# A change to a kernel

A Trainium2 kernel in Tile for eight cores. Each change is traced through the code before it is run; then its result is given, and at the end why.

## The inputs

From the reference program:

~~~python
kernel_name = 'mk_flamingo_gated_d1_seqx_r2_b7317b'
~~~

The reference program's inputs, by name, type and shape, before any split over the cores:

~~~text
x: bfloat16 [16, 224, 512]
ctx_1024: bfloat16 [16, 750, 512]
ctxb_2048x32: bfloat16 [16, 750, 32]
g_xattn: bfloat16 [1]
g_ffn: bfloat16 [1]
L0_xattn_Wq: bfloat16 [512, 512]
L0_xattn_bq: bfloat16 [512]
L0_xattn_Wk: bfloat16 [512, 512]
L0_xattn_bk: bfloat16 [512]
L0_xattn_Wv: bfloat16 [512, 512]
L0_xattn_bv: bfloat16 [512]
L0_xattn_Wo: bfloat16 [512, 512]
L0_xattn_bo: bfloat16 [512]
L0_ffn_router_w: bfloat16 [512, 16]
L0_ffn_wg_r: bfloat16 [16, 512, 128]
L0_ffn_wu_r: bfloat16 [16, 512, 128]
L0_ffn_wd_r: bfloat16 [16, 128, 512]
L0_ffn_wg_s: bfloat16 [2, 512, 256]
L0_ffn_wu_s: bfloat16 [2, 512, 256]
L0_ffn_wd_s: bfloat16 [2, 256, 512]
~~~

## The kernel

This version passes the check below. Parts that the changes do not touch are left out, as marked.

~~~python
import concourse.bass as bass
import concourse.tile as tile
from concourse import mybir
from concourse.masks import make_identity
F32 = mybir.dt.float32
F16 = mybir.dt.float16
BF16 = mybir.dt.bfloat16
I32 = mybir.dt.int32
U32 = mybir.dt.uint32
ALU = mybir.AluOpType
ACT = mybir.ActivationFunctionType
AX = mybir.AxisListType
SCALE = 1.0 / 32.0 ** 0.5
SAFE = 64.0
SAFE2 = (SAFE / SCALE) ** 2
NE = 16
KP = 125
def input_shard_spec():
    b = ("core_a", "core_b", "hbm")
    return {
        "x": (b, None, None),
        "ctx_1024": (b, None, None),
        "ctxb_2048x32": (b, None, None),
    }
def rstd_newton(nc, pool, var, rstd, shape, tag):
    v = pool.tile(shape, F32, name="nv" + tag)
    yi = pool.tile(shape, I32, name="nyi" + tag)
    a = pool.tile(shape, F32, name="na" + tag)
    y = pool.tile(shape, F32, name="ny" + tag)
# ... lines 30 to 38 left out
PB = 10
WARM = 9
TS = 64
TSH = 6
NV = 6
NT = NE + NV
NS = NT * TS
NC = NS // 128
NG = (NT + 3) // 4
def kernel(tc, ins, outs):
# ... lines 49 to 53 left out
    with es:
        cp = es.enter_context(tc.sbuf_pool(name="const", bufs=1))
        wk = es.enter_context(tc.sbuf_pool(name="work", bufs=2))
        es2 = ExitStack()
        ap_ = es2.enter_context(tc.sbuf_pool(name="attn", bufs=1))
        dp = es.enter_context(tc.tile_pool(name="dram", bufs=1, space=bass.MemoryType.DRAM))
        pp = es.enter_context(tc.psum_pool(name="psA", bufs=1))
        x_sb = ap_.tile([112, 4, 512], BF16, name="x_sb")
        en_sb = ap_.tile([KP, 12, 32], BF16, name="en_sb")
        bt = cp.tile([12, 128], BF16, name="bt")
        bo_bc = ap_.tile([112, 512], BF16, name="bo_bc")
        g_sb = cp.tile([128, 2], BF16, name="g_sb")
        wq = ap_.tile([128, 4, 512], BF16, name="wq")
        wkk = ap_.tile([128, 4, 512], BF16, name="wkk")
        wv = ap_.tile([128, 4, 512], BF16, name="wv")
        wo = cp.tile([128, 4, 512], BF16, name="wo")
        rw = cp.tile([128, 4, 16], BF16, name="rw")
        wgs = cp.tile([128, 2, 4, 256], BF16, name="wgs")
        wus = cp.tile([128, 2, 4, 256], BF16, name="wus")
        wds = cp.tile([128, 4, 512], BF16, name="wds")
        wgr = cp.tile([128, 16, 4, 128], BF16, name="wgr")
        wur = cp.tile([128, 16, 4, 128], BF16, name="wur")
        wdr = cp.tile([128, 16, 512], BF16, name="wdr")
        def ctx_tile(b):
            return ap_.tile([KP, 6, 512], BF16, name="ctx_sb", tag="ctx")
        def load_ctx(b, t):
            for h in range(2):
                nc.sync.dma_start(out=t[:, 3 * h : 3 * h + 3, :], in_=ctx[b].rearrange("(p k) d -> p k d", k=6)[:, 3 * h : 3 * h + 3, :])
        def load_x(b):
            nc.sync.dma_start(out=x_sb[:, 2 * b : 2 * b + 2, :], in_=x[b].rearrange("(i p) d -> p i d", p=112))
        ctx_sb = [ctx_tile(0), None]
        def load_en(b):
            nc.sync.dma_start(out=en_sb[:, b * 6 : b * 6 + 6, :], in_=en[b].rearrange("(p k) d -> p k d", k=6))
# ... lines 87 to 112 left out
        wz = cp.tile([128, 128], BF16, name="wz")
        nc.vector.memset(wz[:], 0.0)
        idf = cp.tile([128, 128], F32, name="idf")
        make_identity(nc, idf[:])
        idb = cp.tile([128, 128], BF16, name="idb")
        idh = cp.tile([128, 128], F16, name="idh")
        ones_b = cp.tile([128, 32], BF16, name="ones_b")
        nc.vector.memset(ones_b[:], 1.0)
        ones_f = cp.tile([2, 128], F32, name="ones_f")
        nc.vector.memset(ones_f[:], 1.0)
        hm = cp.tile([128, 4], BF16, name="hm")
# ... lines 124 to 126 left out
        hmf = cp.tile([128, 4], F32, name="hmf")
        nc.vector.tensor_copy(hmf[:], hm[:])
        io_ri = cp.tile([112, 112], I32, name="io_ri")
        nc.gpsimd.iota(io_ri[:], pattern=[[1, 112]], base=0, channel_multiplier=0)
        io_ci = cp.tile([112, 1], I32, name="io_ci")
        nc.gpsimd.iota(io_ci[:], pattern=[[0, 1]], base=0, channel_multiplier=1)
        io_r = cp.tile([112, 112], F32, name="io_r")
        io_c = cp.tile([112, 1], F32, name="io_c")
        tri = cp.tile([112, 112], BF16, name="tri")
        onesm = cp.tile([112, 112], BF16, name="onesm")
        u64 = cp.tile([16, 16], BF16, name="u64")
        u1 = cp.tile([16, 16], BF16, name="u1")
        def route_consts():
            nc.vector.tensor_copy(io_r[:], io_ri[:])
            nc.vector.tensor_copy(io_c[:], io_ci[:])
            nc.vector.memset(onesm[:], 1.0)
            nc.vector.tensor_scalar(tri[:], io_r[:], io_c[:], None, op0=ALU.is_gt)
            nc.vector.tensor_scalar(u64[:], io_r[0:16, 0:16], io_c[0:16], float(TS), op0=ALU.is_gt, op1=ALU.mult)
            nc.vector.tensor_scalar(u1[:], io_r[0:16, 0:16], io_c[0:16], None, op0=ALU.is_ge)
        tg = cp.tile([128, 2], F32, name="tg")
        xnT = ap_.tile([128, 4, 448], F16, name="xnT")
        qT = ap_.tile([128, 4, 448], F16, name="qT")
        kT = ap_.tile([128, 4, 2, 6, 128], F16, name="kT")
        v_sb = ap_.tile([KP, 12, 512], BF16, name="v_sb")
        oT = cp.tile([128, 4, 448], F16, name="oT")
        gate_bc = ap_.tile([128, 2, 750], F16, name="gate_bc")
        bs = ap_.tile([112, 512], F32, name="bs")
        xb = cp.tile([112, 4, 512], F32, name="xb")
        x2 = xb
        xn2T = cp.tile([128, 4, 448], F16, name="xn2T")
        bcol = cp.tile([128, 12], F32, name="bcol")
        flag_i = cp.tile([1, 1], I32, name="flag_i")
        xs_d = [dp.tile([NS, 512], F16, name=f"xs_d{b}") for b in range(1)]
        y_d = [dp.tile([NS, 512], BF16, name=f"y_d{b}") for b in range(1)]
        posu = [cp.tile([112, 4], U32, name=f"posu{b}") for b in range(1)]
        expi = [cp.tile([1, NV], I32, name=f"expi{b}") for b in range(1)]
        w2s = cp.tile([112, 2, 2], F32, name="w2s")
        combT_d = dp.tile([16, 224], F16, name="combT_d")
        comb1 = [None]
        zt = ap_.tile([128, 512], F16, name="zt")
        nc.gpsimd.memset(zt[:], 0.0)
        mx = cp.tile([128, 12], F32, name="mx")
# ... lines 169 to 171 left out
        def mmt(shape, dt, name):
            return pp.tile(shape, dt, name=name, tag="mm", bufs=2)
        def sct():
            return pp.tile([128, 2, 512], F32, name="sc", tag="sc", bufs=3)
        def scv(shape, dt, name):
            return pp.tile(shape, dt, name=name, tag="sc", bufs=3)
        gh = wk.tile([KP, 12], F32, name="gh", bufs=1)
        def gate1(b):
            bb = slice(b * 6, b * 6 + 6)
            es_ = wk.tile([KP, 6], F32, name="es_")
            em = wk.tile([KP, 1], F32, name="em")
            nc.vector.tensor_reduce(es_[:], en_sb[:, bb, :], axis=AX.X, op=ALU.add, apply_absolute_value=True)
            nc.vector.tensor_reduce(em[:], es_[:], axis=AX.X, op=ALU.max)
            return es_, em
        def gate1t(em):
            emt = mmt([1, KP], F32, "emt")
            nc.tensor.transpose(emt[:], em[:], idf[0:KP, 0:KP])
            return emt
        def gate2(b, es_, emt):
            em1 = wk.tile([1, 1], F32, name="em1")
            nc.vector.tensor_reduce(em1[:], emt[:], axis=AX.X, op=ALU.max)
            nc.vector.tensor_scalar(em1[:], em1[:], 32e-8, None, op0=ALU.add)
            nc.vector.reciprocal(em1[:], em1[:])
            emb = mmt([KP, 1], F32, "emb")
            nc.tensor.matmul(emb[:], lhsT=ones_f[0:1, 0:KP], rhs=em1[:], start=True, stop=True)
            gt = wk.tile([KP, 6], F32, name="gt")
            nc.vector.tensor_scalar(gt[:], es_[:], emb[:], 0.1, op0=ALU.mult, op1=ALU.is_gt)
            nc.vector.tensor_scalar(gh[:, b * 6 : b * 6 + 6], gt[:], 0.9, 0.1, op0=ALU.mult, op1=ALU.add)
            gw = ap_.tile([KP, 6, 128], F16, name="gw", tag="gw")
            nc.gpsimd.tensor_copy(gw[:], gh[:, b * 6 : b * 6 + 6].unsqueeze(2).to_broadcast([KP, 6, 128]))
            return gw
        def gate3(b, gw):
            for c in range(2):
                gp = mmt([128, 3, KP], F32, "gp")
                for j in range(3):
                    nc.tensor.matmul(gp[:, j, :], lhsT=gw[:, c * 3 + j, :], rhs=idh[0:KP, 0:KP], start=True, stop=True)
                nc.scalar.activation(gate_bc[:, b, c * 375 : c * 375 + 375], gp[:].rearrange("p a c -> p (a c)"), ACT.Copy)
        def ln1a(b):
            mv = wk.tile([112, 2, 2], F32, name="mv", bufs=1)
            for i in range(2):
                st = wk.tile([112, 6], F32, name="st")
                nc.vector.bn_stats(st[:], x_sb[:, 2 * b + i, :])
                nc.vector.bn_aggr(mv[:, i, :], st[:])
            return mv
        def ln1b(b, mv):
            rs = wk.tile([112, 2, 1], F32, name="rs", bufs=1)
            rstd_newton(nc, wk, mv[:, :, 1:2], rs[:], [112, 2, 1], "1")
            xns = []
            for i in range(2):
                xn = wk.tile([112, 512], F16, name="xn")
                nc.vector.tensor_scalar(xn[:], x_sb[:, 2 * b + i, :], mv[:, i, 0:1], rs[:, i, :], op0=ALU.subtract, op1=ALU.mult)
                xns.append(xn)
            return xns
        def ln1_t(b, xns):
            for i in range(2):
                t = 2 * b + i
                tp = mmt([128, 4, 112], F16, "tp")
                for k in range(4):
                    nc.tensor.transpose(tp[:, k, :], xns[i][:].rearrange("p (a k) -> p k a", k=4)[:, k, :], idh[0:112, 0:112])
                nc.scalar.activation(xnT[:, :, t * 112 : t * 112 + 112], tp[:], ACT.Copy)
        def qproj(b):
            for d2 in range(2):
                qp = mmt([128, 2, 224], F32, "qp")
                for j in range(2):
                    for k in range(4):
                        d = d2 * 2 + j
                        nc.tensor.matmul(qp[:, j, :], lhsT=wq[:, k, d * 128 : d * 128 + 128], rhs=xnT[:, k, b * 224 : b * 224 + 224], start=(k == 0), stop=(k == 3))
                for j in range(2):
                    d = d2 * 2 + j
                    nc.vector.tensor_scalar(qT[:, d, b * 224 : b * 224 + 224], qp[:, j, :], bcol[:, d : d + 1], None, op0=ALU.add)
        ctxT = {}
        def ctx_transpose(b, kts):
            if b not in ctxT:
                ctxT[b] = ap_.tile([128, 4, 750], BF16, name="ctxT", tag="ctxT")
            for kt in kts:
                tp = mmt([128, 4, 128], BF16, "tpc")
                for k in range(4):
                    nc.tensor.transpose(tp[:, k, 0:KP], ctx_sb[b][:, kt, :].rearrange("p (a k) -> p k a", k=4)[:, k, :], idb[0:KP, 0:KP])
                dst = ctxT[b][:, :, kt * KP : kt * KP + KP]
                if b == 0 and kt not in (3, 4):
                    nc.scalar.activation(dst, tp[:, :, 0:KP], ACT.Copy)
                else:
                    nc.vector.tensor_copy(dst, tp[:, :, 0:KP])
# ... lines 255 to 267 left out
        def vproj(b, kts):
            for kt in kts:
                vp = mmt([KP, 512], F32, "vp")
                for k in range(4):
                    nc.tensor.matmul(vp[:], lhsT=ctxT[b][:, k, kt * KP : kt * KP + KP], rhs=wv[:, k, :], start=(k == 0), stop=(k == 3))
                if kt == kts[-1]:
                    nc.scalar.activation(v_sb[:, b * 6 + kt, :], vp[:], ACT.Copy)
                else:
                    nc.vector.tensor_copy(v_sb[:, b * 6 + kt, :], vp[:])
        pt = {}
        def scores(b, d, half):
            units = [(0, 0), (0, 1), (1, 0)] if half == 0 else [(1, 1), (2, 0), (2, 1)]
            scs = [sct() for _ in units]
            def mm(u, kk, hh):
                kp_, hp = units[u]
                h, kt = hp * 2 + hh, kp_ * 2 + kk
                nc.tensor.matmul(
                    scs[u][:, hh, kk * 224 : kk * 224 + 224],
                    lhsT=kT[32 * h : 32 * h + 32, d, b, kt, :], rhs=qT[32 * h : 32 * h + 32, d, b * 224 : b * 224 + 224],
                    start=True, stop=True,
                )
            for kk in range(2):
                for u in range(2):
                    for hh in range(2):
                        mm(u, kk, hh)
            for kk in range(2):
                for hh in range(2):
                    mm(2, kk, hh)
            for u, (kp_, hp) in enumerate(units):
                p = ap_.tile([128, 2, 448], BF16, name="p", tag="p", bufs=PB)
                nc.scalar.activation(p[:], scs[u][:, :, 0:448], ACT.Exp, scale=SCALE)
                pt[(b, d, kp_, hp)] = p
            if (b, d) == (1, 3):
                return
            hp = half
            ps = ap_.tile([128, 2, 448], BF16, name="ps", tag="ps", bufs=4)
            nc.gpsimd.tensor_tensor(ps[:], pt[(b, d, 0, hp)][:], pt[(b, d, 1, hp)][:], op=ALU.add)
            pt[(b, d, hp)] = ps
        def pv(b, d):
            acc = mmt([128, 2, 224], F32, "acc")
            def val(kts, hs):
                for kt in kts:
                    for h in hs:
                        p = pt[(b, d, kt // 2, h // 2)]
                        nc.tensor.matmul(
                            acc[32 * h : 32 * h + 32, 0, :], lhsT=v_sb[:, b * 6 + kt, d * 128 + h * 32 : d * 128 + h * 32 + 32],
                            rhs=p[0:KP, h % 2, (kt % 2) * 224 : (kt % 2) * 224 + 224],
                            start=(kt == 0), stop=(kt == 5), skip_group_check=True, tile_position=(0, 32 * h),
                        )
            def den(src, hs, last):
                for kk in range(2):
                    for h in hs:
                        p = pt[(b, d, h // 2)] if src == 3 else pt[(b, d, src, h // 2)]
                        nc.tensor.matmul(
                            acc[32 * h : 32 * h + 32, 1, :], lhsT=ones_b[0:KP, :], rhs=p[0:KP, h % 2, kk * 224 : kk * 224 + 224],
                            start=False, stop=(last and kk == 1), skip_group_check=True, tile_position=(0, 32 * h),
                        )
            if (b, d) == (1, 3):
                val(range(4), range(4))
                den(0, range(4), False)
                den(1, range(4), False)
                val((4, 5), (0, 1))
                den(2, (0, 1), True)
                den(2, (2, 3), True)
                val((4, 5), (2, 3))
            else:
                val(range(6), range(4))
                den(2, range(4), False)
                den(3, range(4), True)
            r = wk.tile([128, 224], F32, name="r")
            nc.scalar.activation(r[:], acc[:, 1, :], ACT.Ln)
            nc.scalar.activation(r[:], r[:], ACT.Exp, scale=-1.0)
            nc.vector.tensor_tensor(oT[:, d, b * 224 : b * 224 + 224], acc[:, 0, :], r[:], op=ALU.mult)
        def norms_sq(b):
            qs = ap_.tile([128, 4, 224], BF16, name="qsq")
            nc.gpsimd.tensor_tensor(qs[:], qT[:, :, b * 224 : b * 224 + 224], qT[:, :, b * 224 : b * 224 + 224], op=ALU.mult)
            return qs
        ksqs = {}
        def ksq_(b, d):
            ks = ap_.tile([128, 6, 128], BF16, name="ksq", bufs=3)
            nc.gpsimd.tensor_tensor(ks[:], kT[:, d, b], kT[:, d, b], op=ALU.mult)
            ksqs[(b, d)] = ks
        def norms(b, ds, qs=None):
            nk = mmt([128, 20, 4], F32, "nk")
            for i, d in enumerate(ds):
                for j in range(6):
                    nc.tensor.matmul(nk[:, i * 6 + j, :], lhsT=ksqs[(b, d)][:, j, :], rhs=hm[:], start=True, stop=True)
            if qs is not None:
                for d in range(4):
                    for i in range(2):
                        nc.tensor.matmul(nk[0:112, 12 + d * 2 + i, :], lhsT=qs[:, d, i * 112 : i * 112 + 112], rhs=hm[:], start=True, stop=True)
                nc.vector.tensor_reduce(mx[0:112, b : b + 1], nk[0:112, 12:20, :].rearrange("p a b -> p (a b)"), axis=AX.X, op=ALU.max)
            nc.vector.tensor_reduce(mx[:, 4 + 2 * b + ds[0] // 2 : 5 + 2 * b + ds[0] // 2], nk[:, 0:12, :].rearrange("p a b -> p (a b)"), axis=AX.X, op=ALU.max)
        def bound():
            m1 = wk.tile([128, 2], F32, name="m1", bufs=1)
# ... lines 363 to 367 left out
            m2 = wk.tile([1, 2], F32, name="m2", bufs=1)
            nc.vector.tensor_reduce(m2[:], mxt[:], axis=AX.X, op=ALU.max)
            m3 = wk.tile([1, 1], F32, name="m3", bufs=1)
# ... lines 371 to 373 left out
        bvw = ap_.tile([128, 4, 112], BF16, name="bvw")
        def bias_pre():
            for d in range(4):
                nc.gpsimd.tensor_copy(bvw[:, d, :], bcol[:, 8 + d : 9 + d].to_broadcast([128, 112]))
        def bias_out():
            bp = mmt([112, 512], F32, "bp")
            for d in range(4):
                nc.tensor.matmul(bp[:], lhsT=bvw[:, d, :], rhs=wo[:, d, :], start=(d == 0), stop=(d == 3))
            nc.vector.tensor_tensor(bs[:], bp[:], bo_bc[:], op=ALU.add)
            nc.vector.tensor_scalar(bs[:], bs[:], tg[0:112, 0:1], None, op0=ALU.mult)
        def set_xb(ts):
            for t in ts:
                nc.gpsimd.tensor_tensor(xb[:, t, :], x_sb[:, t, :], bs[:], op=ALU.add)
        def oproj(b, mv2, psf):
            for i in range(2):
                t = b * 2 + i
                op2 = psf([112, 512], F32, "op2")
                for d in range(4):
                    nc.tensor.matmul(op2[:], lhsT=oT[:, d, t * 112 : t * 112 + 112], rhs=wo[:, d, :], start=(d == 0), stop=(d == 3))
                nc.vector.scalar_tensor_tensor(x2[:, t, :], in0=op2[:], scalar=tg[0:112, 0:1], in1=xb[:, t, :], op0=ALU.mult, op1=ALU.add)
                st2 = wk.tile([112, 6], F32, name="st2")
                nc.vector.bn_stats(st2[:], x2[:, t, :])
                nc.vector.bn_aggr(mv2[:, i, :], st2[:])
        def ln2(b, psf):
            mv2 = wk.tile([112, 2, 2], F32, name="mv2")
            rs2 = wk.tile([112, 2, 1], F32, name="rs2")
            oproj(b, mv2, psf)
            rstd_newton(nc, wk, mv2[:, :, 1:2], rs2[:], [112, 2, 1], "2")
            xns = []
            for i in range(2):
                t = b * 2 + i
                xn = wk.tile([112, 512], F16, name="xn2", bufs=4)
                nc.vector.tensor_scalar(xn[:], x2[:, t, :], mv2[:, i, 0:1], rs2[:, i, :], op0=ALU.subtract, op1=ALU.mult)
                xns.append(xn)
            return xns
        def ln2_t(b, xns, psf, act):
            for i in range(2):
                t = b * 2 + i
                tp = psf([128, 4, 112], F16, "tp2")
                for k in range(4):
                    nc.tensor.transpose(tp[:, k, :], xns[i][:].rearrange("p (a k) -> p k a", k=4)[:, k, :], idh[0:112, 0:112])
                if act:
                    nc.scalar.activation(xn2T[:, :, t * 112 : t * 112 + 112], tp[:], ACT.Copy)
                else:
                    nc.vector.tensor_copy(xn2T[:, :, t * 112 : t * 112 + 112], tp[:])
        def router(b, psf):
            lp = psf([112, 2, 16], F32, "lp")
            for i in range(2):
                t = b * 2 + i
                for k in range(4):
                    nc.tensor.matmul(lp[:, i, :], lhsT=xn2T[:, k, t * 112 : t * 112 + 112], rhs=rw[:, k, :], start=(k == 0), stop=(k == 3))
            lg = wk.tile([112, 2, 16], F32, name="lg")
            nc.vector.tensor_copy(lg[:], lp[:])
            t8 = wk.tile([112, 2, 8], F32, name="t8")
            i8 = wk.tile([112, 2, 8], U32, name="i8")
            nm2 = wk.tile([112, 2, 1], F32, name="nm2")
            ee = wk.tile([112, 2, 16], F32, name="ee")
            zz = wk.tile([112, 2], F32, name="zz")
            e2 = wk.tile([112, 2, 2], F32, name="e2")
            for i in range(2):
                nc.vector.max(t8[:, i, :], lg[:, i, :])
                nc.vector.max_index(i8[:, i, :], t8[:, i, :], lg[:, i, :])
            nc.vector.tensor_scalar(nm2[:], t8[:, :, 0:1], -1.0, None, op0=ALU.mult)
            for i in range(2):
                nc.scalar.activation(ee[:, i, :], lg[:, i, :], ACT.Exp, bias=nm2[:, i, :], accum_out=zz[:, i : i + 1])
                nc.scalar.activation(e2[:, i, :], t8[:, i, 0:2], ACT.Exp, bias=nm2[:, i, :])
            sm = wk.tile([112, 2], F32, name="sm2")
            nc.vector.tensor_reduce(sm[:], e2[:], axis=AX.X, op=ALU.add)
            nc.vector.scalar_tensor_tensor(sm[:], in0=zz[:], scalar=1e-9, in1=sm[:], op0=ALU.mult, op1=ALU.add)
            nc.vector.reciprocal(sm[:], sm[:])
            fi = wk.tile([112, 2, 2], F32, name="fi")
            nc.vector.tensor_copy(fi[:], i8[:, :, 0:2])
            if b == 1:
                w2 = wk.tile([112, 2, 2], F32, name="w2")
                nc.vector.tensor_tensor(w2[:], e2[:], sm[:].unsqueeze(2).to_broadcast([112, 2, 2]), op=ALU.mult)
                comb = wk.tile([112, 2, 16], F32, name="comb")
                c2 = wk.tile([112, 2, 16], F32, name="c2")
                for i in range(2):
                    nc.vector.tensor_scalar(comb[:, i, :], io_r[:, 0:16], fi[:, i, 0:1], w2[:, i, 0:1], op0=ALU.is_equal, op1=ALU.mult)
                    nc.vector.tensor_scalar(c2[:, i, :], io_r[:, 0:16], fi[:, i, 1:2], w2[:, i, 1:2], op0=ALU.is_equal, op1=ALU.mult)
                nc.vector.tensor_tensor(comb[:], comb[:], c2[:], op=ALU.add)
                return comb
            nc.vector.scalar_tensor_tensor(
                w2s[:], in0=e2[:], scalar=tg[0:112, 1:2], in1=sm[:].unsqueeze(2).to_broadcast([112, 2, 2]), op0=ALU.mult, op1=ALU.mult
            )
            oh = wk.tile([112, 2, 2, 16], BF16, name="oh")
            nc.vector.tensor_tensor(
                oh[:].rearrange("p i k e -> p (i k) e"), io_r[:, 0:16].unsqueeze(1).to_broadcast([112, 4, 16]),
                fi[:].rearrange("p i k -> p (i k)").unsqueeze(2).to_broadcast([112, 4, 16]), op=ALU.is_equal,
            )
            m = wk.tile([112, 2, 16], BF16, name="m")
            nc.vector.tensor_tensor(m[:], oh[:, :, 0, :], oh[:, :, 1, :], op=ALU.add)
            return oh, m, fi
        def route2(b, m, psf):
            ct = psf([16, 112], F32, "ct")
            for i in range(2):
                nc.tensor.matmul(ct[:], lhsT=m[:, i, :], rhs=onesm[:], start=(i == 0), stop=(i == 1))
            ti = wk.tile([16, 112], I32, name="ti")
            nc.vector.tensor_scalar(ti[:], ct[:], float(TS - 1), None, op0=ALU.add)
            nc.vector.tensor_scalar(ti[:], ti[:], TSH, None, op0=ALU.logical_shift_right)
            tT = wk.tile([16, 112], BF16, name="tT")
            nc.vector.tensor_scalar(tT[:], ti[:], -1.0, 0.0, op0=ALU.add, op1=ALU.max)
            return tT
        def route3(b, oh, m, fi, tT, xns, psf):
            pr = psf([112, 4, 16], F32, "pr")
            nc.tensor.matmul(pr[:, 0, :], lhsT=tri[:], rhs=m[:, 0, :], start=True, stop=True)
            nc.tensor.matmul(pr[:, 1, :], lhsT=tri[:], rhs=m[:, 1, :], start=True, stop=False)
            nc.tensor.matmul(pr[:, 1, :], lhsT=onesm[:], rhs=m[:, 0, :], start=False, stop=True)
            nc.tensor.matmul(pr[:, 2, :], lhsT=tT[:], rhs=u64[:], start=True, stop=True)
            nc.tensor.matmul(pr[:, 3, :], lhsT=tT[:], rhs=u1[:], start=True, stop=True)
            tmp = wk.tile([112, 2, 2, 2, 16], F32, name="tmp")
            for k in range(2):
                nc.vector.tensor_tensor(tmp[:, 0, :, k, :], oh[:, :, k, :], pr[:, 0:2, :], op=ALU.mult)
            nc.vector.tensor_tensor(
                tmp[:, 1].rearrange("p i k e -> p (i k) e"), oh[:].rearrange("p i k e -> p (i k) e"), pr[:, 2, :].unsqueeze(1).to_broadcast([112, 4, 16]), op=ALU.mult
            )
            pf = wk.tile([112, 2, 4], F32, name="pf")
            nc.vector.tensor_reduce(pf[:].rearrange("p a j -> p (a j)"), tmp[:].rearrange("p a i k e -> p (a i k) e"), axis=AX.X, op=ALU.add)
            r_, q_ = pf[:, 0, :], pf[:, 1, :]
            d_ = wk.tile([112, 4], F32, name="d_")
            nc.vector.tensor_scalar(q_, q_, float((NE - 1) * TS), None, op0=ALU.add)
            nc.vector.scalar_tensor_tensor(d_[:], in0=fi[:].rearrange("p i k -> p (i k)"), scalar=float(TS), in1=q_, op0=ALU.mult, op1=ALU.subtract)
            nc.vector.scalar_tensor_tensor(d_[:], in0=r_, scalar=float(TS), in1=d_[:], op0=ALU.is_lt, op1=ALU.mult)
            nc.vector.tensor_tensor(q_, q_, r_, op=ALU.add)
            nc.vector.tensor_tensor(posu[b][:], q_, d_[:], op=ALU.add)
            ins_ = []
            for i in range(2):
                for k in range(2):
                    j = 2 * i + k
                    r = nc.gpsimd.indirect_dma_start(
                        out=xs_d[b][:, :], out_offset=bass.IndirectOffsetOnAxis(ap=posu[b][:, j : j + 1], axis=0), in_=xns[i][:], in_offset=None
                    )
                    for p_ in ins_:
                        tc.declare_no_dep(r.ins, p_.ins, reason="each scatter writes rows of its own")
                    ins_.append(r)
            ec = wk.tile([1, NV, 16], F32, name="ec")
            nc.vector.tensor_tensor(
                ec[:], pr[0:1, 3, :].unsqueeze(1).to_broadcast([1, NV, 16]), io_r[0:1, 0:NV].unsqueeze(2).to_broadcast([1, NV, 16]), op=ALU.is_le
            )
            ef = wk.tile([1, NV], F32, name="ef")
            nc.vector.tensor_reduce(ef[:], ec[:], axis=AX.X, op=ALU.add)
            nc.vector.tensor_scalar(expi[b][:], ef[:], float(NE - 1), None, op0=ALU.min)
        def router2(b, comb, psf):
            cT = psf([16, 2, 112], F32, "cT")
            for i in range(2):
                nc.tensor.transpose(cT[:, i, :], comb[:, i, :], idf[0:112, 0:112])
            cs = wk.tile([16, 224], F16, name="cs")
            nc.vector.tensor_copy(cs[:], cT[:].rearrange("p a b -> p (a b)"))
            nc.sync.dma_start(out=combT_d[:, :], in_=cs[:])
            nc.sync.dma_start(out=comb1[0][:], in_=combT_d[:, :].partition_broadcast(128))
        with tc.manual_schedule(engines={mybir.EngineType.PE, mybir.EngineType.DVE, mybir.EngineType.Activation}):
            wps = scv([128, 512], F32, "wps")
            def warm(n):
                for i in range(n):
                    nc.tensor.matmul(wps[:, 0:128], lhsT=wz[:], rhs=wz[:], start=True, stop=True)
            warm(4 * WARM)
            nc.scalar.activation(tg[:], g_sb[:], ACT.Tanh)
            nc.scalar.preload_act_table_set("natural_log_exp_and_others")
            nc.vector.tensor_copy(idb[:], idf[:])
# ... lines 533 to 535 left out
            mv0 = ln1a(0)
            warm(20)
            gw0 = gate2(0, es0, emt0)
            xn0 = ln1b(0, mv0)
            ctx_transpose(0, range(3))
            warm(6)
            gate3(0, gw0)
            ctx_transpose(0, range(3, 6))
            btp = mmt([128, 12], BF16, "btp")
            nc.tensor.transpose(btp[:], bt[:], idb[0:12, 0:12])
            nc.vector.tensor_copy(bcol[:], btp[:])
# ... lines 547 to 572 left out
        with tc.manual_schedule(engines={mybir.EngineType.PE}):
# ... lines 574 to 602 left out
            kproj(1, 3)
            xn2_0 = ln2(0, mmt)
            pv(1, 0)
            scores(1, 2, 0)
            norms(1, [0, 1], qs1)
            pv(1, 1)
            scores(1, 2, 1)
            ln2_t(0, xn2_0, mmt, False)
            oh0, m0_, fi0 = router(0, mmt)
            norms(1, [2, 3])
            scores(1, 3, 0)
            tT0 = route2(0, m0_, mmt)
            bound()
            pv(1, 2)
            scores(1, 3, 1)
            route3(0, oh0, m0_, fi0, tT0, xn2_0, mmt)
            pv(1, 3)
        flag = nc.values_load(flag_i[0:1, 0:1], min_val=0, max_val=1)
        with tc.If(flag > 0):
            with tc.sbuf_pool(name="fb", bufs=1) as fp:
                with tc.For_i(0, 4, 1) as dd, tc.For_i(0, 2, 1) as bb, tc.For_i(0, 2, 1) as qq:
                    qd = fp.tile([128, 112], F16, name="qd")
                    nc.vector.tensor_copy(qd[:], qT[:, bass.ds(dd, 1), bass.ds(bb * 224 + qq * 112, 112)].rearrange("p a t -> p (a t)"))
                    of = fp.tile([128, 112], F32, name="of")
                    for j in range(4):
                        qm = fp.tile([128, 112], F16, name="qm")
                        nc.vector.tensor_scalar(qm[:], qd[:], hmf[:, j : j + 1], None, op0=ALU.mult)
                        sp = sct()
                        for c in range(2):
                            nc.tensor.matmul(
                                sp[0:112, c, 0:384], lhsT=qm[:],
                                rhs=kT[:, bass.ds(dd, 1), bass.ds(bb, 1), 3 * c : 3 * c + 3, :].rearrange("p a b k c -> p (a b k c)"),
                                start=True, stop=True,
                            )
                        spv = sp[0:112, :, 0:384].rearrange("p c (k n) -> p c k n", n=128)[:, :, :, 0:KP]
                        nm = fp.tile([112, 1], F32, name="nm")
                        nc.vector.tensor_reduce(nm[:], spv, axis=AX.XYZ, op=ALU.max)
                        nc.vector.tensor_scalar(nm[:], nm[:], -SCALE, None, op0=ALU.mult)
                        pe = fp.tile([112, 2, 3, KP], F32, name="pe")
                        sm = fp.tile([112, 1], F32, name="sm")
                        nc.scalar.activation(pe[:], spv, ACT.Exp, bias=nm[:], scale=SCALE, accum_out=sm[:])
                        nc.vector.reciprocal(sm[:], sm[:])
                        pn = fp.tile([112, 750], F16, name="pn")
                        nc.vector.tensor_scalar(pn[:], pe[:].rearrange("p a k c -> p (a k c)"), sm[:], None, op0=ALU.mult)
                        ptp = scv([KP, 6, 112], F16, "ptp")
                        for kt in range(6):
                            nc.tensor.transpose(ptp[:, kt, :], pn[:, kt * KP : kt * KP + KP], idh[0:112, 0:112])
                        pts = fp.tile([KP, 6, 112], F16, name="pts")
                        nc.vector.tensor_copy(pts[:], ptp[:])
                        op_ = mmt([128, 112], F32, "op_")
                        for kt in range(6):
                            nc.tensor.matmul(
                                op_[:], lhsT=v_sb[:, bass.ds(bb * 6 + kt, 1), bass.ds(dd * 128, 128)].rearrange("p a c -> p (a c)"), rhs=pts[:, kt, :],
                                start=(kt == 0), stop=(kt == 5),
                            )
                        if j == 0:
                            nc.vector.tensor_scalar(of[:], op_[:], hmf[:, j : j + 1], None, op0=ALU.mult)
                        else:
                            nc.vector.scalar_tensor_tensor(of[:], in0=op_[:], scalar=hmf[:, j : j + 1], in1=of[:], op0=ALU.mult, op1=ALU.add)
                    nc.vector.tensor_copy(oT[:, bass.ds(dd, 1), bass.ds(bb * 224 + qq * 112, 112)].rearrange("p a t -> p (a t)"), of[:])
                set_xb(range(2))
                xf = ln2(0, mmt)
                ln2_t(0, xf, mmt, False)
                ohf, mf, ff = router(0, mmt)
                route3(0, ohf, mf, ff, route2(0, mf, mmt), xf, mmt)
        es2.close()
        with tc.sbuf_pool(name="ffn", bufs=1, reuse_waits="tile") as fpool:
            every = [fpool.tile([112, 8, 512], BF16, name=f"every{t}") for t in range(4)]
            chunks = []
            for c in range(4):
                n, m = c // 2, (c % 2) * 128
                chunks.append((lambda k, n=n, m=m: wgs[:, n, k, m : m + 128], lambda k, n=n, m=m: wus[:, n, k, m : m + 128], wds[:, c, :], None))
            comb1[0] = fpool.tile([128, 16, 224], F16, name="comb1")
            for e in range(NE):
                chunks.append((lambda k, e=e: wgr[:, e, k, :], lambda k, e=e: wur[:, e, k, :], wdr[:, e, :], e))
            class Ffn:
                def __init__(self, t0, nt, nc_=1):
                    self.nc_ = nc_
                    self.t0, self.nt, self.b = t0, nt, t0 // 2
                    self.g = 4 // nt
                    self.pend = []
                    self.accs = None
                    self.nd = 0
                def down(self):
                    if self.accs is None:
                        self.accs = [mmt([112, 512], F32, "ac") for i in range(self.nc_)]
                    h, cs_ = self.pend.pop(0)
                    for c in range(self.nc_):
                        self.part(c, h, cs_)
                    self.nd += 1
                def part(self, c, h, cs_):
                    w = 512 // self.nc_
                    for j, ci in enumerate(cs_):
                        nc.tensor.matmul(
                            self.accs[c][:, 0:w], lhsT=h[:, j, :], rhs=chunks[ci][2][:, c * w : c * w + w],
                            start=(ci == 0), stop=(ci == 19),
                        )
                def grp(self, gi, lag=2):
                    c0, g, b = gi * self.g, self.g, self.b
                    n = self.nt * 112
                    xs = slice(self.t0 * 112, self.t0 * 112 + n)
                    cs0 = (self.t0 % 2) * 112
                    gu = sct()
                    for w in range(2):
                        for j in range(g):
                            for k in range(4):
                                nc.tensor.matmul(gu[:, w, j * n : j * n + n], lhsT=chunks[c0 + j][w](k), rhs=xn2T[:, k, xs], start=(k == 0), stop=(k == 3))
                    sg = fpool.tile([128, g, n], F16, name="sg", tag="sg", bufs=4)
                    nc.scalar.activation(sg[:].rearrange("p a c -> p (a c)"), gu[:, 0, 0:448], ACT.Silu)
                    h = fpool.tile([128, g, n], F16, name="h", tag="h", bufs=6)
                    e = chunks[c0][3]
                    s2 = sg
                    if e is not None:
                        s2 = fpool.tile([128, g, n], F16, name="s2", tag="s2", bufs=4)
                        nc.vector.tensor_tensor(s2[:], sg[:], comb1[0][:, e : e + g, cs0 : cs0 + n], op=ALU.mult)
                    nc.vector.tensor_tensor(h[:].rearrange("p a c -> p (a c)"), gu[:, 1, 0:448], s2[:].rearrange("p a c -> p (a c)"), op=ALU.mult)
                    self.pend.append((h, [c0 + j for j in range(g)]))
                    if len(self.pend) > lag:
                        self.down()
                def finish(self):
                    while self.pend:
                        self.down()
                    mines = []
                    for i in range(self.nt):
                        t = self.t0 + i
                        mine = fpool.tile([112, 512], BF16, name=f"mine{t}")
                        nc.vector.scalar_tensor_tensor(mine[:], in0=self.accs[i][:], scalar=tg[0:112, 1:2], in1=x2[:, t, :], op0=ALU.mult, op1=ALU.add)
                        mines.append((t, mine))
                    return mines
                def finish_halves(self, cc):
                    t = self.t0
                    hs, self.pend = self.pend, []
                    mine = [fpool.tile([112, 256], BF16, name=f"mineh{c}") for c in range(2)]
# ... lines 736 to 743 left out
            class Shared:
                def __init__(self, b):
                    self.b = b
                    self.pend = []
                    self.accs = None
                    self.nd = 0
                def down(self):
                    if self.accs is None:
                        self.accs = [mmt([112, 512], F32, "ac") for i in range(2)]
                    h, cs_ = self.pend.pop(0)
                    for i in range(2):
                        for j, ci in enumerate(cs_):
                            nc.tensor.matmul(
                                self.accs[i][:], lhsT=h[:, j, i * 112 : i * 112 + 112], rhs=chunks[ci][2],
                                start=(self.nd == 0 and j == 0), stop=(self.nd == 1 and j == 1),
                            )
                    self.nd += 1
                def grp(self, gi):
                    c0, xs = gi * 2, slice(self.b * 224, self.b * 224 + 224)
                    gu = sct()
                    for w in range(2):
                        for j in range(2):
                            for k in range(4):
                                nc.tensor.matmul(gu[:, w, j * 224 : j * 224 + 224], lhsT=chunks[c0 + j][w](k), rhs=xn2T[:, k, xs], start=(k == 0), stop=(k == 3))
                    sg = fpool.tile([128, 448], F16, name="sg", tag="sg", bufs=4)
                    nc.scalar.activation(sg[:], gu[:, 0, 0:448], ACT.Silu)
                    h = fpool.tile([128, 2, 224], F16, name="h", tag="h", bufs=6)
                    nc.vector.tensor_tensor(h[:].rearrange("p a c -> p (a c)"), gu[:, 1, 0:448], sg[:], op=ALU.mult)
                    self.pend.append((h, [c0, c0 + 1]))
            class Sparse:
                def __init__(self, b):
                    self.b = b
                    self.xs = fpool.tile([128, NC, 512], F16, name="xs", tag="xs", bufs=1)
                    self.xsT = fpool.tile([128, 4, NS], F16, name="xsT", tag="xsT", bufs=1)
                    self.pend = []
                    self.nd = 0
                    v = xs_d[b][:, :].rearrange("(c p) d -> p c d", p=128)
                    for c0 in range(0, NC, 4):
                        c1 = min(NC, c0 + 4)
                        nc.sync.dma_start(out=self.xs[:, c0:c1, :], in_=v[:, c0:c1, :])
                    self.wov = fpool.tile([128, NV, 3, 512], BF16, name="wov", tag="wov", bufs=1)
                    for j in range(NV):
# ... lines 786 to 792 left out
                def gw_(self, w, t, k):
                    if t < NE:
                        return (wgr, wur)[w][:, t, k, :]
                    return self.wov[:, t - NE, w, k * 128 : k * 128 + 128]
                def dw_(self, t):
                    return wdr[:, t, :] if t < NE else self.wov[:, t - NE, 2, :]
                def tr(self, g):
                    cs_ = [c for c in (2 * g, 2 * g + 1) if c < NC]
                    tp = scv([128, 2, 1024], F16, "tpx")
                    for j, c in enumerate(cs_):
                        for k in range(4):
                            nc.tensor.transpose(tp[:, j, k * 128 : k * 128 + 128], self.xs[:, c, :].rearrange("p (a k) -> p k a", k=4)[:, k, :], idh[:])
                    n = len(cs_)
                    dst = self.xsT[:, :, cs_[0] * 128 : cs_[0] * 128 + n * 128].rearrange("p k (j s) -> p j k s", j=n)
                    src = tp[:, 0:n, 0:512].rearrange("p j (k s) -> p j k s", k=4)
                    if g % 2 == 0:
                        nc.scalar.activation(dst, src, ACT.Copy)
                    else:
                        nc.vector.tensor_copy(dst, src)
                def grp(self, g):
                    ts = [t for t in range(4 * g, 4 * g + 4) if t < NT]
                    n = len(ts) * TS
                    gu = sct()
                    for j, t in enumerate(ts):
                        for w in range(2):
                            for k in range(4):
                                nc.tensor.matmul(
                                    gu[:, w, j * TS : j * TS + TS], lhsT=self.gw_(w, t, k), rhs=self.xsT[:, k, t * TS : t * TS + TS], start=(k == 0), stop=(k == 3)
                                )
                        self.y(1 if len(ts) == 4 else 2)
                    sg = fpool.tile([128, 448], F16, name="sg", tag="sg", bufs=4)
                    nc.scalar.activation(sg[:, 0:n], gu[:, 0, 0:n], ACT.Silu)
                    h = fpool.tile([128, 2, 224], F16, name="h", tag="h", bufs=6)
                    hv = h[:].rearrange("p a c -> p (a c)")
                    nc.vector.tensor_tensor(hv[:, 0:n], gu[:, 1, 0:n], sg[:, 0:n], op=ALU.mult)
                    self.pend += [(hv[:, j // 2 * 128 : j // 2 * 128 + 128], t) for j, t in enumerate(ts)]
                def y(self, n):
                    for _ in range(n):
# ... lines 831 to 834 left out
                        if j == 0:
                            self.ys = fpool.tile([128, 512], BF16, name="ys", tag="ys", bufs=6)
# ... lines 837 to 846 left out
                def combine(self):
                    b = self.b
                    ygs = []
                    for i in range(2):
                        for k in range(2):
                            yg = fpool.tile([112, 512], BF16, name=f"yg{i}{k}")
# ... lines 853 to 857 left out
                    for i in range(2):
                        for k in range(2):
                            t = 2 * b + i
                            nc.vector.scalar_tensor_tensor(x2[:, t, :], in0=ygs[2 * i + k][:], scalar=w2s[:, i, k : k + 1], in1=x2[:, t, :], op0=ALU.mult, op1=ALU.add)
            def add_shared(sh):
                for i in range(2):
                    t = 2 * sh.b + i
                    nc.vector.scalar_tensor_tensor(x2[:, t, :], in0=sh.accs[i][:], scalar=tg[0:112, 1:2], in1=x2[:, t, :], op0=ALU.mult, op1=ALU.add)
            def final(b, sh=None):
                mines = []
                for i in range(2):
                    t = 2 * b + i
                    mine = fpool.tile([112, 512], BF16, name=f"mine{t}")
                    if sh is None:
                        nc.vector.tensor_copy(mine[:], x2[:, t, :])
                    else:
                        nc.vector.scalar_tensor_tensor(mine[:], in0=sh.accs[i][:], scalar=tg[0:112, 1:2], in1=x2[:, t, :], op0=ALU.mult, op1=ALU.add)
                    mines.append((t, mine))
                return mines
            def outv(t):
                return out.rearrange("(r b) (i p) d -> b i p r d", b=2, p=112)[t // 2, t % 2]
            def send(cc, sem, ev, mine, dst):
                inc = cc.remote_dma_broadcast_einops(ev, mine, remote_sem=sem, repeat="R p c -> S p R c")
                cc.wait_inc(sem, inc, acquire=[ev])
                nc.sync.dma_start(out=dst, in_=ev)
            with tc.manual_schedule(engines={mybir.EngineType.PE, mybir.EngineType.Pool}):
                s0, f2, f3 = Shared(0), Ffn(2, 1), Ffn(3, 1, 2)
                s0.grp(0)
                xn2_1 = ln2(1, scv)
                p0 = Sparse(0)
                s0.grp(1)
                s0.down()
                s0.down()
                add_shared(s0)
                p0.tr(0)
                p0.tr(1)
                ln2_t(1, xn2_1, scv, True)
                cb1 = router(1, scv)
                p0.grp(0)
                p0.tr(2)
                p0.grp(1)
                p0.tr(3)
                p0.grp(2)
                router2(1, cb1, scv)
                p0.tr(4)
                for g in range(3, NG):
                    p0.grp(g)
                    if g + 2 < NG:
                        p0.tr(g + 2)
                p0.y(2)
                f2.grp(0, 9)
                p0.y(3)
                f2.grp(1, 9)
                p0.y(3)
                p0.combine()
                m0 = final(0)
                for gi in range(2, 5):
                    f2.grp(gi)
                with tc.collective(replica_groups=[list(range(8))], shared_outs=[ev[:] for ev in every], sems=5) as cc:
                    for t, mine in m0:
# ... lines 918 to 925 left out
~~~

## The check

Each version is built for the chip and then run in the instruction-level simulator with its race detector on. The run must end, and the outputs must be finite and agree with the reference within bounds. A version can fail by a data race, a semaphore race, a deadlock, NaN or inf, wrong values, a read of memory that it has not written, or a refusal by the build. The simulator fills memory that was never written with NaN and refuses most reads of bytes that still belong to an earlier tile. Tile gives a tile its slot at its first write; tiles of one tag take their slots in the order in which the code first writes them, while other ready work may be reordered; a deadlock over slots is found when the kernel is built.

## Change 1, to the kernel above

~~~diff
--- before.py
+++ after.py
@@ -175,6 +175,10 @@
             return pp.tile([128, 2, 512], F32, name="sc", tag="sc", bufs=3)
         def scv(shape, dt, name):
             return pp.tile(shape, dt, name=name, tag="sc", bufs=3)
+        def warm(n):
+            wps = mmt([128, 512], F32, "wps")
+            for i in range(n):
+                nc.tensor.matmul(wps[:, 0:128], lhsT=wz[:], rhs=wz[:], start=True, stop=True)
         gh = wk.tile([KP, 12], F32, name="gh", bufs=1)
         def gate1(b):
             bb = slice(b * 6, b * 6 + 6)
@@ -429,23 +433,34 @@
             nm2 = wk.tile([112, 2, 1], F32, name="nm2")
             ee = wk.tile([112, 2, 16], F32, name="ee")
             zz = wk.tile([112, 2], F32, name="zz")
-            e2 = wk.tile([112, 2, 2], F32, name="e2")
+            e2 = wk.tile([112, 2, 2], F32, name="e2")[:]
             for i in range(2):
                 nc.vector.max(t8[:, i, :], lg[:, i, :])
                 nc.vector.max_index(i8[:, i, :], t8[:, i, :], lg[:, i, :])
             nc.vector.tensor_scalar(nm2[:], t8[:, :, 0:1], -1.0, None, op0=ALU.mult)
-            for i in range(2):
+            if b == 1:
+                dl = wk.tile([112, 2, 18], F32, name="dl")
+                ex = wk.tile([112, 2, 18], F32, name="ex")
+                nc.vector.tensor_tensor(dl[:, :, 0:16], lg[:], t8[:, :, 0:1].to_broadcast([112, 2, 16]), op=ALU.subtract)
+                nc.vector.tensor_tensor(dl[:, :, 16:18], t8[:, :, 0:2], t8[:, :, 0:1].to_broadcast([112, 2, 2]), op=ALU.subtract)
+                nc.scalar.activation(dl[:], dl[:], ACT.Tanh, scale=0.5)
+                nc.vector.tensor_scalar(ex[:], dl[:], -1.0, 1.0, op0=ALU.mult, op1=ALU.add)
+                nc.vector.reciprocal(ex[:], ex[:])
+                nc.vector.scalar_tensor_tensor(ex[:], in0=dl[:], scalar=1.0, in1=ex[:], op0=ALU.add, op1=ALU.mult)
+                e2 = ex[:, :, 16:18]
+                nc.vector.tensor_reduce(zz[:], ex[:, :, 0:16], axis=AX.X, op=ALU.add)
+            for i in range(2) if b == 0 else ():
                 nc.scalar.activation(ee[:, i, :], lg[:, i, :], ACT.Exp, bias=nm2[:, i, :], accum_out=zz[:, i : i + 1])
                 nc.scalar.activation(e2[:, i, :], t8[:, i, 0:2], ACT.Exp, bias=nm2[:, i, :])
             sm = wk.tile([112, 2], F32, name="sm2")
-            nc.vector.tensor_reduce(sm[:], e2[:], axis=AX.X, op=ALU.add)
+            nc.vector.tensor_reduce(sm[:], e2, axis=AX.X, op=ALU.add)
             nc.vector.scalar_tensor_tensor(sm[:], in0=zz[:], scalar=1e-9, in1=sm[:], op0=ALU.mult, op1=ALU.add)
             nc.vector.reciprocal(sm[:], sm[:])
             fi = wk.tile([112, 2, 2], F32, name="fi")
             nc.vector.tensor_copy(fi[:], i8[:, :, 0:2])
             if b == 1:
                 w2 = wk.tile([112, 2, 2], F32, name="w2")
-                nc.vector.tensor_tensor(w2[:], e2[:], sm[:].unsqueeze(2).to_broadcast([112, 2, 2]), op=ALU.mult)
+                nc.vector.tensor_tensor(w2[:], e2, sm[:].unsqueeze(2).to_broadcast([112, 2, 2]), op=ALU.mult)
                 comb = wk.tile([112, 2, 16], F32, name="comb")
                 c2 = wk.tile([112, 2, 16], F32, name="c2")
                 for i in range(2):
@@ -454,7 +469,7 @@
                 nc.vector.tensor_tensor(comb[:], comb[:], c2[:], op=ALU.add)
                 return comb
             nc.vector.scalar_tensor_tensor(
-                w2s[:], in0=e2[:], scalar=tg[0:112, 1:2], in1=sm[:].unsqueeze(2).to_broadcast([112, 2, 2]), op0=ALU.mult, op1=ALU.mult
+                w2s[:], in0=e2, scalar=tg[0:112, 1:2], in1=sm[:].unsqueeze(2).to_broadcast([112, 2, 2]), op0=ALU.mult, op1=ALU.mult
             )
             oh = wk.tile([112, 2, 2, 16], BF16, name="oh")
             nc.vector.tensor_tensor(
@@ -521,11 +536,12 @@
             nc.vector.tensor_copy(cs[:], cT[:].rearrange("p a b -> p (a b)"))
             nc.sync.dma_start(out=combT_d[:, :], in_=cs[:])
             nc.sync.dma_start(out=comb1[0][:], in_=combT_d[:, :].partition_broadcast(128))
+        def shared0(gu):
+            for w, ws in enumerate((wgs, wus)):
+                for j in range(2):
+                    for k in range(4):
+                        nc.tensor.matmul(gu[:, w, j * 224 : j * 224 + 224], lhsT=ws[:, 0, k, j * 128 : j * 128 + 128], rhs=xn2T[:, k, 0:224], start=(k == 0), stop=(k == 3))
         with tc.manual_schedule(engines={mybir.EngineType.PE, mybir.EngineType.DVE, mybir.EngineType.Activation}):
-            wps = scv([128, 512], F32, "wps")
-            def warm(n):
-                for i in range(n):
-                    nc.tensor.matmul(wps[:, 0:128], lhsT=wz[:], rhs=wz[:], start=True, stop=True)
             warm(4 * WARM)
             nc.scalar.activation(tg[:], g_sb[:], ACT.Tanh)
             nc.scalar.preload_act_table_set("natural_log_exp_and_others")
@@ -616,9 +632,13 @@
             pv(1, 2)
             scores(1, 3, 1)
             route3(0, oh0, m0_, fi0, tT0, xn2_0, mmt)
+            warm(6)
             pv(1, 3)
+            gu0 = sct()
+            shared0(gu0)
         flag = nc.values_load(flag_i[0:1, 0:1], min_val=0, max_val=1)
         with tc.If(flag > 0):
+            fb = sct()
             with tc.sbuf_pool(name="fb", bufs=1) as fp:
                 with tc.For_i(0, 4, 1) as dd, tc.For_i(0, 2, 1) as bb, tc.For_i(0, 2, 1) as qq:
                     qd = fp.tile([128, 112], F16, name="qd")
@@ -627,7 +647,7 @@
                     for j in range(4):
                         qm = fp.tile([128, 112], F16, name="qm")
                         nc.vector.tensor_scalar(qm[:], qd[:], hmf[:, j : j + 1], None, op0=ALU.mult)
-                        sp = sct()
+                        sp = fb
                         for c in range(2):
                             nc.tensor.matmul(
                                 sp[0:112, c, 0:384], lhsT=qm[:],
@@ -644,11 +664,11 @@
                         nc.vector.reciprocal(sm[:], sm[:])
                         pn = fp.tile([112, 750], F16, name="pn")
                         nc.vector.tensor_scalar(pn[:], pe[:].rearrange("p a k c -> p (a k c)"), sm[:], None, op0=ALU.mult)
-                        ptp = scv([KP, 6, 112], F16, "ptp")
+                        ptp = fb[0:KP, 0, :].bitcast(F16)[:, 0:672].rearrange("p (a c) -> p a c", a=6)
                         for kt in range(6):
                             nc.tensor.transpose(ptp[:, kt, :], pn[:, kt * KP : kt * KP + KP], idh[0:112, 0:112])
                         pts = fp.tile([KP, 6, 112], F16, name="pts")
-                        nc.vector.tensor_copy(pts[:], ptp[:])
+                        nc.vector.tensor_copy(pts[:], ptp)
                         op_ = mmt([128, 112], F32, "op_")
                         for kt in range(6):
                             nc.tensor.matmul(
@@ -665,6 +685,7 @@
                 ln2_t(0, xf, mmt, False)
                 ohf, mf, ff = router(0, mmt)
                 route3(0, ohf, mf, ff, route2(0, mf, mmt), xf, mmt)
+                shared0(gu0)
         es2.close()
         with tc.sbuf_pool(name="ffn", bufs=1, reuse_waits="tile") as fpool:
             every = [fpool.tile([112, 8, 512], BF16, name=f"every{t}") for t in range(4)]
@@ -758,13 +779,14 @@
                                 start=(self.nd == 0 and j == 0), stop=(self.nd == 1 and j == 1),
                             )
                     self.nd += 1
-                def grp(self, gi):
+                def grp(self, gi, gu=None):
                     c0, xs = gi * 2, slice(self.b * 224, self.b * 224 + 224)
-                    gu = sct()
-                    for w in range(2):
-                        for j in range(2):
-                            for k in range(4):
-                                nc.tensor.matmul(gu[:, w, j * 224 : j * 224 + 224], lhsT=chunks[c0 + j][w](k), rhs=xn2T[:, k, xs], start=(k == 0), stop=(k == 3))
+                    if gu is None:
+                        gu = sct()
+                        for w in range(2):
+                            for j in range(2):
+                                for k in range(4):
+                                    nc.tensor.matmul(gu[:, w, j * 224 : j * 224 + 224], lhsT=chunks[c0 + j][w](k), rhs=xn2T[:, k, xs], start=(k == 0), stop=(k == 3))
                     sg = fpool.tile([128, 448], F16, name="sg", tag="sg", bufs=4)
                     nc.scalar.activation(sg[:], gu[:, 0, 0:448], ACT.Silu)
                     h = fpool.tile([128, 2, 224], F16, name="h", tag="h", bufs=6)
@@ -882,18 +904,19 @@
                 nc.sync.dma_start(out=dst, in_=ev)
             with tc.manual_schedule(engines={mybir.EngineType.PE, mybir.EngineType.Pool}):
                 s0, f2, f3 = Shared(0), Ffn(2, 1), Ffn(3, 1, 2)
-                s0.grp(0)
-                xn2_1 = ln2(1, scv)
+                nc.scalar.preload_act_table_set("silu_and_others")
+                xn2_1 = ln2(1, mmt)
+                s0.grp(0, gu0)
                 p0 = Sparse(0)
                 s0.grp(1)
                 s0.down()
                 s0.down()
-                add_shared(s0)
                 p0.tr(0)
                 p0.tr(1)
+                p0.grp(0)
                 ln2_t(1, xn2_1, scv, True)
+                add_shared(s0)
                 cb1 = router(1, scv)
-                p0.grp(0)
                 p0.tr(2)
                 p0.grp(1)
                 p0.tr(3)
~~~

### Trace

1. Hunks in order.
 - `warm(n)` moves up; each call writes a new `wps` in tag `mm` (2 slots, one bank each) instead of one `sc` tile.
 - `router`: `e2` becomes an AP. For `b == 1`, new SBUF tiles `dl` and `ex` [112,2,18] F32 replace two Exp activations per `i` with one Tanh and DVE arithmetic.
 - `shared0(gu)` is new; the old `wps`/`warm` lines go.
 - The end of the PE block gains `warm(6)`, `gu0 = sct()` and `shared0(gu0)`.
 - The `If` gains one `fb = sct()` used for `sp` and `ptp`, and a second `shared0(gu0)`.
 - `Shared.grp` takes an optional `gu`.
 - The FFN block gains a table preload; `ln2(1, ...)` moves to `mm` and ahead of `s0.grp(0, gu0)`; `p0.grp(0)` moves before `ln2_t`; `add_shared` moves after it.

2. Early `warm` calls. Can the second `mm` slot be held by something later in the same PE order? Call the slots A and B. `warm(36)` takes A, `emt0` B, `warm(20)` A again after its own earlier matmuls, and `emb` waits for B. B is released by `tensor_reduce(em1[:], emt[:]...)`, which `gate2` issues before the `emb` matmul and which needs only `emt`. `warm(6)` comes after three `tpc` tiles, each drained by an ACT copy that needs no later matmul. `wps` has no reader, so its release needs only its own matmuls. Further calls in the unprinted lines cannot be traced. No cycle in the printed ones.

3. `warm(6)` before `pv(1, 3)`. The latest `mm` tiles are acc(1,2), `pr`, `wps`, acc(1,3). `wps` waits on acc(1,2), whose readers are Ln and the multiply into `oT`. acc(1,3) waits on `pr` or `wps`. The readers of `pr` need `oh`, `fi` and `io_r`, nothing from `pv(1,3)`. Do bits left by `wps` damage acc, where `den` uses `start=False`? `val(range(4), range(4))` comes first, with `start=(kt == 0)` in each of four quadrants. The Trainium skill's PSUM page states that such a matmul clears the whole 2 KiB bank over the quadrants it writes, so columns 224 to 447 are overwritten first and then added to. Stale zeros or bits do not survive.

4. `shared0(gu0)`: who wrote its inputs? `xn2T[:, k, 0:224]` comes from `ln2_t(0, xn2_0, mmt, False)`, tiles t=0 (0:112) and t=1 (112:224), issued earlier. The weights are `wgs[:, 0, k, j*128 ...]`; chunks 0 and 1 give n=0, m=0 and 128, so they match the old lambdas. `wgs` and `wus` have no printed load; the loading lines are left out. The main-path code after this point shows no load of them, so nothing printed puts that load after the new read. `gu[:, w, j*224:...]` covers columns 0:448 of bank w, as in the old loop.

5. `gu0` slot. `scores(1, 3, 1)` fills three `sc` tiles; their Exp reads release them, and the destination `p` tiles wait on earlier `pv` calls in PE order. `gu0` takes one freed slot and stays until Silu in `s0.grp(0, gu0)`. Two slots remain. Inside the `If` only `fb` needs one; `ln2`, `ln2_t`, `router`, `route2` and `route3` there use `mmt`. `op_` is also `mm`. No third `sc` tile is requested.

6. `fb` in the fallback. `sp` uses [0:112, c, 0:384] F32; `ptp` is bank 0 as F16, elements 0:672 = 1344 bytes, under 2048. Is `sp` still needed when the transposes write? `nm` and `pe` read `spv`, and `pn` depends on `pe`; transposes read `pn`, so the data chain orders them. For j=1 the matmul overwrites after `tensor_copy(pts[:], ptp)`, a WAR on the same tile. Each matmul has `start=True`. Transposes write F16 from F16; 112 is an even run starting at multiples of 224 bytes, which meets the whole-word pairing rule in the Trainium skill's PSUM page. Trips j=2, 3 repeat this; across loop trips the tile loop's back edge is a barrier. `fb` is obtained outside the loops and first written inside them; the printed code shows nothing that contradicts it.

7. Second `shared0(gu0)` in the `If`. `gu0` has no reader before it, and the rewrite follows the rewritten `xn2T`; every column group restarts with k=0. Whether the branch runs or not, the later Silu reads fully written columns 0:448.

8. Router arithmetic for b=1. `dl` = logit minus top, at most 0, in columns 0:16 and 16:18, all 18 written before Tanh. The formula (1+tanh(x/2))/(1-tanh(x/2)) equals exp(x). With x=0: tanh 0, 1·1 = 1. With x=-10: numerator about 9e-5, denominator about 2, result 4.5e-5 with absolute error of order 1e-7. With x very negative: 0/2 = 0. The denominator stays between 1 and 2, so `reciprocal` cannot meet zero. `zz` enters only scaled by 1e-9, and sum(e2) is at least 1. In-place `ex` has identical in and out patterns. `e2 = ex[:, :, 16:18]` has shape [112,2,2], suiting both uses. `ee` and the first `e2` are neither written nor read for b=1; `nm2` is written and unused. No NaN source.

9. `mm` during FFN. `ln2(1, mmt)` takes both slots for `op2`, each drained by the `x2` write and needing no later PE work. `s0.down()` then takes both as `ac`, held until `add_shared`, now after `tr(0)`, `tr(1)`, `grp(0)` and `ln2_t(1)`. Does anything between need `mm`? `tr` uses `scv`, `grp` uses `sct`, `ln2_t(..., scv, ...)` uses `sc`. `grp(0)` calls `self.y(1)` four times; the body of `y` is partly unprinted, but `pend` is filled only at the end of `grp(0)`, so no `h` exists for a matmul yet. `grp(1)` is the first that finds `pend` filled, and it follows `add_shared`. The DVE work of `add_shared` needs only the finished `ac` tiles and `x2`.

10. `sc` order in FFN: gu0, gu, tpx0, tpx1, gu(p0), tp2, tp2, lp. Each release is an ACT or DVE read that waits on nothing later. `p0.grp(0)` reads xsT columns 0:256, which `tr(0)` writes (chunks 0 and 1), with `tr(0)` before it. Moving `add_shared` keeps its writes to `x2` t=0,1 before `combine` and `final(0)`.

11. The preload names a table set; it changes no data operand. Per the Trainium skill's ScalarE page, a load is normally inserted before an activation that needs one, so Tanh and Silu each find their table.

12. Weighing: no certain fault was found. The riskiest new access is the long-lived `gu0`, closed by the restart at k=0 in both calls and by `sc` demand of at most two beside it in the `If`. The residual risk is `fb` first written inside the loops, and unprinted `warm` calls. The forecast is a pass.

Verdict before the run: it passes the check (chance of passing: 76 in 100).

### Result

The version passed the check.

## Why change 1 passed

A near version deadlocked:

~~~text
concourse.bass_interp.DeadlockException: Deadlock detected!
Tile sc_1788 (needed by I-1747, BassTileLoopBlock from kernel.py::642) is waiting for a slot of tag 'sc' (without tag= or offset=, a tile's tag is its name) of pool 'psA' (bufs=3); only 1 of that tag's slots is held (by sc_1711), but this control-flow block can't start until as many are free as its body uses.
If the tiles on a line above must be live at the same time, raise bufs= for their tag or give some of them another tag.
Core 0 deadlocked waiting for tile slot sc_1788 (space=PSUM, bytes=524288, tag=Some("sc_psA_106")) in instruction I-1747
[cut]
~~~

From that version to this one:

~~~diff
--- before.py
+++ after.py
@@ -639,4 +639,5 @@
         flag = nc.values_load(flag_i[0:1, 0:1], min_val=0, max_val=1)
         with tc.If(flag > 0):
+            fb = sct()
             with tc.sbuf_pool(name="fb", bufs=1) as fp:
                 with tc.For_i(0, 4, 1) as dd, tc.For_i(0, 2, 1) as bb, tc.For_i(0, 2, 1) as qq:
@@ -647,5 +648,5 @@
                         qm = fp.tile([128, 112], F16, name="qm")
                         nc.vector.tensor_scalar(qm[:], qd[:], hmf[:, j : j + 1], None, op0=ALU.mult)
-                        sp = sct()
+                        sp = fb
                         for c in range(2):
                             nc.tensor.matmul(
@@ -664,9 +665,9 @@
                         pn = fp.tile([112, 750], F16, name="pn")
                         nc.vector.tensor_scalar(pn[:], pe[:].rearrange("p a k c -> p (a k c)"), sm[:], None, op0=ALU.mult)
-                        ptp = scv([KP, 6, 112], F16, "ptp")
+                        ptp = fb[0:KP, 0, :].bitcast(F16)[:, 0:672].rearrange("p (a c) -> p a c", a=6)
                         for kt in range(6):
                             nc.tensor.transpose(ptp[:, kt, :], pn[:, kt * KP : kt * KP + KP], idh[0:112, 0:112])
                         pts = fp.tile([KP, 6, 112], F16, name="pts")
-                        nc.vector.tensor_copy(pts[:], ptp[:])
+                        nc.vector.tensor_copy(pts[:], ptp)
                         op_ = mmt([128, 112], F32, "op_")
                         for kt in range(6):
@@ -905,5 +906,5 @@
                 s0, f2, f3 = Shared(0), Ffn(2, 1), Ffn(3, 1, 2)
                 nc.scalar.preload_act_table_set("silu_and_others")
-                xn2_1 = ln2(1, scv)
+                xn2_1 = ln2(1, mmt)
                 s0.grp(0, gu0)
                 p0 = Sparse(0)
~~~

The change could most easily have broken over the slots of tag `sc` (`bufs=3`). `gu0 = sct()` is written before the `If` and read only in `s0.grp(0, gu0)`, by Silu and then by the multiply into `h`, so it holds one slot across the whole fallback.

In the near version the loop body itself asked for `sp = sct()` and `ptp = scv(...)`. Its message says that `BassTileLoopBlock` cannot start "until as many are free as its body uses", that it waits for `sc_1788`, and that one slot is held, by `sc_1711`. By the printed code that holder is `gu0`, the one `sc` tile filled before the `If` and read after it. So in the near version the loop block waits, before it starts, for as many free slots of tag `sc` as its body uses, as the message puts it; the rule comes from the message. Two slots were free, so the body must have counted as needing three: `j` runs in Python, and the body wrote four `sp` and four `ptp`.

Here `fb = sct()` stands in the `If`, outside the `For_i` loops, and `sp` and `ptp` are views of it. The loops now use one `sc` tile, `fb`, in place of four `sp` and four `ptp`, and the whole `If` needs one slot beside `gu0`. Sharing is safe because `pn` depends on `pe`, the last reader of `spv`, before the transposes write.

`ln2(1, mmt)` also differs: with `gu0` still held, `op2` no longer takes `sc` slots before the multiply into `h` frees it. The message does not name that line, so its share in the deadlock is not shown.

On a chip. No chip run of this version is shown, and a pass in the simulator leaves that open.

The trace in hindsight. The forecast was right. Step 5 decided it: `gu0` held, only `fb` requested in the `If`; step 6 closed the overlap of `sp` and `ptp`. Step 5 treated slots as ordinary waits and did not state the block-entry rule that the message gives. The pass settles, for the build and its slots, the doubt in step 6 on `fb` "first written inside them" and the doubt on unprinted `warm` calls in step 2.

Step 5 has one false detail: `gu0` does not stay only "until Silu", since the multiply into `h` reads `gu[:, 1, 0:448]` after Silu. The slot stays held until that multiply, and the count of slots in the `If` is not affected.

Steps 2, 4 and 9 rested partly on left-out lines.

To carry over. When a PSUM tile is kept live across an `If` or loop, count the slots of its tag that each control-flow block's body needs to start, beside the tile held over it.
